# A change to a kernel

A Trainium2 kernel in raw Bass. Each change is traced through the code before it is run; then its result is given, and at the end why.

## The inputs

From the reference program:

~~~python
kernel_name = 'mk_adaln_ffn_d2_seqx_r8_5d6784'
~~~

The reference program's inputs, by name, type and shape:

~~~text
x: float32 [128, 32, 512]
cond_128: float32 [128, 128]
fside_S_0: float32 [32]
L0_cond_W0: float32 [128, 128]
L0_cond_b0: float32 [128]
L0_cond_W1: float32 [128, 128]
L0_cond_b1: float32 [128]
L0_cond_W2: float32 [128, 8]
L0_cond_b2: float32 [8]
L0_cond_weight: float32 [8, 32, 32, 1]
L0_cond_bias_k: float32 [8, 32]
L0_ffn_W_up: float32 [512, 512]
L0_ffn_gate_w: float32 [4, 512]
L0_ffn_expert_bias: float32 [4]
L0_ffn_lora_A: float32 [4, 8, 512]
L0_ffn_lora_B: float32 [4, 512, 8]
L1_cond_weight: float32 [32, 8, 9]
L1_cond_c_weight: float32 [32, 128]
L1_ffn_W_base: float32 [512, 512]
L1_ffn_b_base: float32 [512]
L1_ffn_W_gate: float32 [8, 512]
L1_ffn_A: float32 [8, 16, 512]
L1_ffn_B: float32 [8, 512, 16]
~~~

## The kernel

This version passes the check below. Parts that the changes do not touch are left out, as marked.

~~~python
from contextlib import ExitStack
import concourse.bass as bass
from concourse import mybir
ALU = mybir.AluOpType
ACT = mybir.ActivationFunctionType
AX_X = mybir.AxisListType.X
F32 = mybir.dt.float32
F32R = mybir.dt.float32r
U32 = mybir.dt.uint32
P = 128
B = 128
C = 32
H = 512
SPT = P // C
NT = B // SPT
NQ = 4
NM = H // NQ
KC = H // P
E0, R0 = 4, 8
Z0 = E0 * R0
E1, R1 = 8, 16
KATT = 8
TAPS = 9
GROUPS = 4
GC = C // GROUPS
NP = 8
NB = H // NP
PADB = NB + 1
GP = 2
CG = C // GP
WIN = 2 * NP
PADT = TAPS + 2 * (NP - 1)
HALF = H // 2
L0W = H + Z0 + E0
L1W = HALF + P + E1
XQ = 16 * SPT
EARLY = 4 * P
SOON = 5
REST = 3
LOWEST = -3.4028234663852886e38
def adaln_ffn(nc, x, cond, fside, W0, b0, W1, b1, W2, b2, wmix, bias_k, w_up, gate_w,
              ebias, lora_a, lora_b, wconv, wctx, w_base, b_base, w_gate, a1, bb1, out):
    x_rows = x.rearrange("b c h -> (b c) h")
    out_rows = out.rearrange("b c h -> (b c) h")
    rows_dram = nc.dram_tensor("agg_rows", [B * C], F32, kind="Internal").ap()
    mix_dram = nc.dram_tensor("agg_mix", [B, C * C], F32, kind="Internal").ap()
    with ExitStack() as ctx:
        def sb(name, shape, dt=F32):
            return ctx.enter_context(nc.sbuf_tensor(name, shape, dt))
        def sem(name):
            return ctx.enter_context(nc.semaphore(name))
        def bank(name, banks=1):
            return ctx.enter_context(nc.psum_tensor(name, [P, banks, 512], F32))
        ps_mix, ps_conv, ps_turn, ps_ct = (bank(n) for n in ("ps_mix", "ps_conv", "ps_turn", "ps_ct"))
        ps_up, ps_base = bank("ps_up", 2), bank("ps_base", 2)
        cond_s, W0_s, W1_s = sb("cond_s", [P, P]), sb("W0_s", [P, P]), sb("W1_s", [P, P])
        W2_s, b0_s, b1_s = sb("W2_s", [P, KATT]), sb("b0_s", [P, 1]), sb("b1_s", [P, 1])
        b2_s, fside_s = sb("b2_s", [P, KATT]), sb("fside_s", [P, GP])
        biask_s, wctx_s = sb("biask_s", [KATT, C]), sb("wctx_s", [C, P])
        wmix_s, wconv_s = sb("wmix_s", [C, KATT, C]), sb("wconv_s", [C, GC * TAPS])
        ebias_s, bbase_s = sb("ebias_s", [P, E0]), sb("bbase_s", [P, H])
        wup_raw, wbase_raw = sb("wup_raw", [P, NQ, H]), sb("wbase_raw", [P, KC, H])
        ga_raw, a1_raw, g1_raw = sb("ga_raw", [Z0 + E0, H]), sb("a1_raw", [P, H]), sb("g1_raw", [E1, H])
        lb_raw, b1m_raw = sb("lb_raw", [P, E0, NQ, R0]), sb("b1m_raw", [P, E1, NQ, R1])
        ident = sb("ident", [P, P])
        quad = sb("quad", [P, SPT])
        lane4 = sb("lane4", [P, SPT])
        tile_of = sb("tile_of", [P, NT])
        group_of, parity_of = sb("group_of", [C, GROUPS]), sb("parity_of", [C, GP])
        iota8, iota_e = sb("iota8", [P, E1]), sb("iota_e", [P, E0, R0])
        condT, wctxT = sb("condT", [P, P]), sb("wctxT", [P, GP, NP, CG])
        h1T, h2T = sb("h1T", [P, P]), sb("h2T", [P, P])
        lg, mx, negm = sb("lg", [P, KATT]), sb("mx", [P, 1]), sb("negm", [P, 1])
        ex, exsum, exrec = sb("ex", [P, KATT]), sb("exsum", [P, 1]), sb("exrec", [P, 1])
        att, attT = sb("att", [P, KATT]), sb("attT", [KATT, P])
        att_spread = sb("att_spread", [P, NT, KATT])
        agg_b = sb("agg_b", [P, C])
        biasT = sb("biasT", [P, GP, B])
        att_b = sb("att_b", [P, NT, KATT])
        wmix_t = sb("wmix_t", [P, C, KATT])
        rows = sb("rows", [P, B * C])
        up_hi, up_lo = sb("up_hi", [P, KC, L0W], F32R), sb("up_lo", [P, KC, L0W], F32R)
        base_hi = sb("base_hi", [P, NQ, 2, L1W], F32R)
        base_lo = sb("base_lo", [P, NQ, 2, L1W], F32R)
        lb_w, lb_tmp = sb("lb_w", [3 * Z0, H], F32R), sb("lb_tmp", [3 * Z0, H], F32R)
        b1_hi, b1_lo = sb("b1_hi", [P, H], F32R), sb("b1_lo", [P, H], F32R)
        base_p, a1_p, g1_p = sb("base_p", [P, KC, H]), sb("a1_p", [P, H]), sb("g1_p", [E1, H])
        taps = sb("taps", [C, GC, PADT])
        taps_q = sb("taps_q", [C, WIN, GP, GC, NP])
        conv_hi, conv_lo = sb("conv_hi", [P, GP, 2, P], F32R), sb("conv_lo", [P, GP, 2, P], F32R)
        wmix_rep = sb("wmix_rep", [C, KATT, SPT, C])
        lane_rep = sb("lane_rep", [P, SPT, C])
        lb_rep = sb("lb_rep", [P, NQ, 3, E0, R0])
        b1m_t = sb("b1m_t", [P, NQ, E1, R1])
        xt = sb("xt", [P, 2, H])
        prod, gsum = sb("prod", [P, C, KATT]), sb("gsum", [P, C])
        mix_w = sb("mix_w", [P, SPT, C])
        wk_s, mix_b = sb("wk_s", [KATT, C * C]), sb("mix_b", [B, C, C])
        mix_all = sb("mix_all", [P, NT, P])
        xtp = sb("xtp", [P, 2, H])
        beat = sb("beat", [P, 1])
        y32, y_hi, y_lo = sb("y32", [P, KC, P]), sb("y_hi", [P, KC, P], F32R), sb("y_lo", [P, KC, P], F32R)
        gl0, m80, ix0 = sb("gl0", [P, 8]), sb("m80", [P, 8]), sb("ix0", [P, 8], U32)
        zm = sb("zm", [P, 3, Z0])
        zT = sb("zT", [3 * Z0, P], F32R)
        x1s = sb("x1s", [P, NP, PADB])
        x1b = sb("x1b", [P, 2, H])
        xq = sb("xq", [P, GP, SPT, PADB])
        xq_hi, xq_lo = sb("xq_hi", [P, GP, SPT, PADB], F32R), sb("xq_lo", [P, GP, SPT, PADB], F32R)
        c32, c_hi, c_lo = sb("c32", [P, GP, SPT * NB]), sb("c_hi", [P, NQ, P], F32R), sb("c_lo", [P, NQ, P], F32R)
        m81, ix1 = sb("m81", [P, 8]), sb("ix1", [P, 8], U32)
        e2, den, erec = sb("e2", [P, 1]), sb("den", [P, 1]), sb("erec", [P, 1])
        r1, route = sb("r1", [P, E1]), sb("route", [P, E1])
        hw = sb("hw", [P, E1, R1])
        hT_hi, hT_lo = sb("hT_hi", [P, P], F32R), sb("hT_lo", [P, P], F32R)
        ot = sb("ot", [P, 2, H])
        in_cond, in_mlp = sem("in_cond"), [sem(f"in_mlp{n}") for n in range(3)]
# ... lines 118 to 141 left out
        prod_done, gsum_done, mixw_done = sem("prod_done"), sem("gsum_done"), sem("mixw_done")
        mix_done, y32_done, yhi_done, ylo_done = sem("mix_done"), sem("y32_done"), sem("yhi_done"), sem("ylo_done")
# ... lines 144 to 146 left out
        in_wk, mixb_done, mixb_ready, mixb_out, mix_in = (sem("in_wk"), sem("mixb_done"), sem("mixb_ready"),
                                                          sem("mixb_out"), sem("mix_in"))
        mix_zero, xtp_done = sem("mix_zero"), sem("xtp_done")
        lb_done, x1_done, x1b_done = sem("lb_done"), sem("x1_done"), sem("x1b_done")
        xqhi_done, xqlo_done, ct_done = sem("xqhi_done"), sem("xqlo_done"), sem("ct_done")
        conv_done, c32_done, chi_done, clo_done = sem("conv_done"), sem("c32_done"), sem("chi_done"), sem("clo_done")
# ... lines 153 to 159 left out
        def up_columns(w, q):
            return w[:, :, 0:H].rearrange("p k (j q m) -> p q k j m", j=2, q=NQ)[:, q]
# ... lines 162 to 166 left out
        LB_FILL = len(fills)
# ... lines 168 to 180 left out
        NF = len(fills)
# ... lines 182 to 190 left out
        def fill_bank(n, parts=P):
            _, _, cnt, width, hi, _ = fills[n]
            v = bank_of[n][0:parts, 0:cnt * width].rearrange("p (k d) -> p k d", k=cnt)
            if n == LB_FILL or n < NQ:
                v = v.rearrange("p k (j m) -> p k j m", j=2)
            elif len(hi.shape) == 4:
                v = v.rearrange("p (j k) d -> p j k d", j=2)
            return v
        def lora_columns(w):
            return w.rearrange("p (j q m) -> p q j m", j=2, q=NQ)
        def once(tile):
            return not isinstance(tile, int) or 0 <= tile < NT
        def soon(tile):
            return isinstance(tile, int) and tile < SOON
        def after(eng, sem, count):
            if not isinstance(count, int) or count > 0:
                eng.wait_ge(sem, count)
        FIRST, LAST = 4, NT - 2
        STEPS = NT + 2
        def iterate(eng, body):
            for i in range(FIRST):
                body(i, i % 2)
            with eng.Fori(FIRST // 2, LAST // 2) as pair:
                body(pair * 2, 0)
                body(pair * 2 + 1, 1)
            for i in range(LAST, STEPS):
                body(i, i % 2)
        def pair_count(i, par, off):
            return (i + (off - (par + off) % 2)) * 8 + 16
        def chunk_major(c, gp):
            return c[:].rearrange("m k (b g o) -> m g b k o", b=SPT, g=GP)[:, gp]
        def turned(gp):
            return ps_ct[:, 0, gp * HALF:(gp + 1) * HALF].rearrange("m (b k o) -> m b k o", b=SPT, k=KC)
        def conv_columns(w):
            return w[:].rearrange("k g b (p o) -> k (b p) g o", p=NP)
        def conv_turns():
            return ps_mix[:, 0].rearrange("k (s g o) -> k s g o", s=WIN, g=GP)
        def columns_of(x):
            return x.rearrange("p (m j r) -> p j r m", j=2, r=NQ)
        def shifted(j):
            return x1s[:, NQ:NP, 0:NB] if j == 0 else x1s[:, 0:NQ, 1:PADB]
        ps_of = (ps_conv, ps_mix)
        def mix_columns(half):
            return mix_b[:, :, half * C // 2:(half + 1) * C // 2].rearrange("b i o -> b o i")
        def move_x(eng, gp, b):
            eng.dma_start(xq[:, gp, b], x1s[b * C + gp * CG:b * C + (gp + 1) * CG]).then_inc(xq_in[gp], 16)
        block = ctx.enter_context(nc.Block())
        @block.sync
        def _(sp):
            def load_x(t, par):
                sp.dma_start(xt[:, par], x_rows[bass.ds(t * P, P), :]).then_inc(x_in[par], 16)
            def load_base(half):
                k2 = slice(half * KC // 2, (half + 1) * KC // 2)
                sp.dma_start(wbase_raw[:, k2], w_base.rearrange("(k p) h -> p k h", p=P)[:, k2])\
                    .then_inc(in_base[half], 16)
            sp.dma_start(cond_s[:], cond).then_inc(in_cond, 16)
            sp.dma_start(W0_s[:], W0).then_inc(in_mlp[0], 16)
# ... lines 248 to 254 left out
            for half in range(2):
                q2 = slice(half * NQ // 2, (half + 1) * NQ // 2)
                sp.dma_start(wup_raw[0:NB, q2], w_up.rearrange("(m j q) h -> j m q h", j=2, q=NQ)[0, :, q2])\
                    .then_inc(in_up[half], 16)
                if half == 0:
                    load_x(0, 0)
# ... lines 261 to 266 left out
            sp.wait_ge(rows_out, 16)
            sp.dma_start(rows[:, 0:EARLY], rows_dram[0:EARLY].partition_broadcast(P)).then_inc(rows_in[0], 16)
            load_x(1, 1)
            sp.dma_start(g1_raw[:], w_gate).then_inc(in_gate, 16)
            sp.dma_start(ebias_s[:], ebias.partition_broadcast(P)).then_inc(in_rows, 16)
            for g in range(GP):
                sp.dma_start(fside_s[:, g:g + 1], fside.rearrange("(g o a) -> g o a", g=GP, a=1)[g].unsqueeze(0)
                             .to_broadcast([NP, CG, 1])).then_inc(in_fside, 16)
            sp.dma_start(a1_raw[:], a1.rearrange("e r d -> (e r) d")).then_inc(in_a1, 16)
            sp.dma_start(bbase_s[:], b_base.partition_broadcast(P)).then_inc(in_rows, 16)
            def body(i, par):
                if once(i):
                    if not isinstance(i, int) or i + 2 < NT:
                        if isinstance(i, int) and i == 0:
                            sp.wait_ge(xtp_done, 1)
                        sp.wait_ge(ylo_done, i + 1)
                        load_x(i + 2, par)
                    sp.wait_ge(x1_done, 2 * (i + 1))
                    for gp in range(GP):
                        for b in range(SPT // 2 + gp):
                            move_x(sp, gp, b)
                if isinstance(i, int) and i < REST:
                    part = (B * C - EARLY) // REST
                    cols = slice(EARLY + i * part, B * C if i == REST - 1 else EARLY + (i + 1) * part)
                    sp.dma_start(rows[:, cols], rows_dram[cols].partition_broadcast(P)).then_inc(rows_in[1], 16)
                if isinstance(i, int) and i == 1:
                    sp.wait_ge(mixb_ready, 2)
                    sp.dma_start(mix_dram, mix_b[:].rearrange("b i o -> b (i o)")).then_inc(mixb_out, 16)
                if isinstance(i, int) and i in (2, 3):
                    if i == 2:
                        sp.wait_ge(mixb_out, 16)
                        sp.wait_ge(mix_zero, 1)
                    for s in range((i - 2) * SPT // 2, (i - 1) * SPT // 2):
                        rows_s = slice(s * C, (s + 1) * C)
                        sp.dma_start(mix_all[rows_s, :, rows_s],
                                     mix_dram.rearrange("(t s) (i o) -> s i t o", s=SPT, o=C)[s]).then_inc(mix_in, 16)
                if once(i - 2):
                    sp.wait_ge(out_done, (i - 1) * 2)
                    sp.dma_start(out_rows[bass.ds((i - 2) * P, P), :], ot[:, par]).then_inc(stored[par], 16)
            iterate(sp, body)
            for par in range(2):
                sp.wait_ge(stored[par], 16 * (NT // 2))
        @block.gpsimd
        def _(pool):
            pool.memset(ident[:], 0.0).then_inc(ident_zero, 1)
            pool.wait_ge(ident_zero, 1)
            pool.affine_select(out=ident[:], in_=ident[:], compare_op=ALU.not_equal, fill=1.0, base=0,
                               pattern=[[-1, P]], channel_multiplier=1).then_inc(ident_ready, 1)
            pool.dma_start(ga_raw[0:Z0], lora_a.rearrange("e r h -> (e r) h")).then_inc(in_small0, 16)
            pool.dma_start(ga_raw[Z0:Z0 + E0], gate_w).then_inc(in_small0, 16)
            for j in range(2):
                pool.dma_start(lb_raw[j * NB:(j + 1) * NB].rearrange("m e q r -> m e (q r)"),
                               lora_b.rearrange("e (m j q) r -> j m e (q r)", j=2, q=NQ)[j]).then_inc(in_small0, 16)
            pool.dma_start(wconv_s[:], wconv.rearrange("o i k -> o (i k)")).then_inc(in_conv, 16)
            pool.iota(iota8[:], [[1, E1]], base=0, channel_multiplier=0,
                      allow_small_or_imprecise_dtypes=True).then_inc(consts_ready, 1)
            pool.iota(iota_e[:], [[1, E0], [0, R0]], base=0, channel_multiplier=0,
                      allow_small_or_imprecise_dtypes=True).then_inc(consts_ready, 1)
            pool.memset(x1s[:], 0.0).then_inc(consts_ready, 1)
            pool.memset(mix_all[:], 0.0).then_inc(mix_zero, 1)
            def make_prod(t):
                after(pool, gsum_done, t * 2)
                pool.tensor_tensor(prod[:], wmix_t[:], att_b[:, bass.ds(t, 1), :].to_broadcast([P, C, KATT]),
                                   ALU.mult).then_inc(prod_done, 1)
            def order_x(t, par):
                pool.tensor_copy(xtp[:, par].rearrange("p (j r m) -> p j r m", j=2, r=NQ), columns_of(xt[:, par]))\
                    .then_inc(xtp_done, 1)
# ... lines 334 to 343 left out
            def order_rows(to, w, done):
                for half in range(2):
                    cols = slice(half * HALF, (half + 1) * HALF)
                    cp = pool.tensor_copy(to[:, cols].rearrange("d (a k m) -> d a k m", a=2, k=NQ),
                                          w[:, cols].rearrange("d (m k a) -> d a k m", a=2, k=NQ))
                cp.then_inc(done, 1)
            pool.wait_ge(in_base[0], 16)
            for dc in range(KC // 2):
                order_rows(base_p[:, dc], wbase_raw[:, dc], basep_ready)
            pool.wait_ge(y32_done, 1)
            pool.wait_ge(yhi_done, 1)
            pool.tensor_tensor(y_lo[:], y32[:], y_hi[:], ALU.subtract).then_inc(ylo_done, 1)
            make_prod(2)
            pool.wait_ge(in_base[1], 16)
# ... lines 358 to 367 left out
            def body(i, par):
                if once(i - 1):
# ... lines 370 to 380 left out
                    for j in range(2):
                        pool.tensor_tensor(columns_of(x1b[:, 1 - par])[:, j], shifted(j), columns_of(bbase_s[:])[:, j],
                                           ALU.add).then_inc(x1b_done, 1)
                if isinstance(i, int) and i + 3 < SOON:
                    make_prod(i + 3)
# ... lines 386 to 389 left out
                if once(i + 1):
                    pool.wait_ge(y32_done, i + 2)
                    pool.wait_ge(yhi_done, i + 2)
                    pool.tensor_tensor(y_lo[:], y32[:], y_hi[:], ALU.subtract).then_inc(ylo_done, 1)
            iterate(pool, body)
        @block.scalar
        def _(act):
            for half in range(2):
                q2 = slice(half * NQ // 2, (half + 1) * NQ // 2)
                act.dma_start(wup_raw[NB:P, q2], w_up.rearrange("(m j q) h -> j m q h", j=2, q=NQ)[1, :, q2])\
                    .then_inc(in_up[half], 16)
            act.wait_ge(ident_ready, 1)
            act.activation(h1T[:, 0:1], ident[:, 0:1], ACT.Gelu).then_inc(table_loaded, 1)
            act.wait_ge(in_mlp[0], 32)
            act.wait_ge(mlp_done, 1)
            act.wait_ge(table_loaded, 1)
            act.activation(h1T[:], ps_mix[:, 0, 0:P], ACT.Gelu, bias=b0_s[:, 0:1]).then_inc(gelu_done, 1)
            act.wait_ge(in_mlp[1], 32)
            act.wait_ge(mlp_done, 2)
            act.activation(h2T[:], ps_mix[:, 0, 0:P], ACT.Gelu, bias=b1_s[:, 0:1]).then_inc(gelu_done, 1)
            act.activation(ex[:, 0:1], ident[:, 0:1], ACT.Exp).then_inc(table_loaded, 1)
            def high_part(n):
                act.wait_ge(fill_done, n + 1)
                if n == LB_FILL:
                    v = fill_bank(n, 3 * Z0)
                    act.activation(lora_columns(lb_w[0:2 * Z0]), v[0:2 * Z0], ACT.Copy).then_inc(fill_hi, 1)
                    act.activation(lora_columns(lb_tmp[2 * Z0:]), v[2 * Z0:], ACT.Copy).then_inc(fill_hi, 1)
                else:
                    act.activation(fills[n][4], fill_bank(n), ACT.Copy).then_inc(fill_hi, 1)
            def x_high(i, gp):
                act.wait_ge(xq_in[gp], i * XQ)
                after(act, conv_done, 2 * i - 3 + gp)
                act.activation(xq_hi[:, gp], xq[:, gp], ACT.Copy).then_inc(xqhi_done, 1)
            def z_high(t):
                act.wait_ge(zt_done, t + 1)
                act.activation(zT[:], ps_turn[0:3 * Z0, 0, 0:P], ACT.Copy).then_inc(zhi_done, 1)
            def conv_out(t):
                act.wait_ge(conv_done, 2 * t + 1)
                after(act, ct_done, 2 * t - 1)
                for b in range(SPT):
                    cols = slice(b * NB, (b + 1) * NB)
                    act.activation(c32[:, 0, cols], ps_of[0][:, 0, cols], ACT.Identity,
                                   bias=biasT[:, 0, bass.ds(t * SPT + b, 1)]).then_inc(c32_done, 1)
            def y_high(t):
                act.wait_ge(y32_done, t + 1)
                act.activation(y_hi[:], y32[:], ACT.Copy).then_inc(yhi_done, 1)
            act.wait_ge(att_step, 3)
            act.wait_ge(table_loaded, 2)
# ... lines 438 to 450 left out
            def body(i, par):
# ... lines 452 to 458 left out
                if once(i - 2):
                    act.wait_ge(ht_done, i - 1)
                    act.activation(hT_hi[:], ps_turn[:, 0, 0:P], ACT.Copy).then_inc(hthi_done, 1)
                if isinstance(i, int) and i == 0:
                    high_part(NF1)
# ... lines 464 to 490 left out
        def _(dve):
# ... lines 492 to 500 left out
            dve.wait_ge(masks_ready, 4)
            dve.tensor_tensor(parity_of[:], group_of[:, 0:GP], group_of[:, GP:GROUPS], ALU.add).then_inc(masks_ready, 1)
            dve.memset(gl0[:], LOWEST).then_inc(masks_ready, 1)
            dve.memset(taps[:], 0.0).then_inc(taps_zero, 1)
            def low_part(n):
                dve.wait_ge(fill_hi, n + 1 + (n >= LB_FILL))
                if n == LB_FILL:
                    dve.tensor_tensor(lora_columns(lb_w[2 * Z0:]), fill_bank(n, 3 * Z0)[2 * Z0:],
                                      lora_columns(lb_tmp[2 * Z0:]), ALU.subtract).then_inc(fill_lo, 1)
                else:
                    dve.tensor_tensor(fills[n][5], fill_bank(n), fills[n][4], ALU.subtract).then_inc(fill_lo, 1)
            def mix_sums(t, half):
                if half == 0:
                    dve.wait_ge(prod_done, t + 1)
                    after(dve, mixw_done, t * 2)
                o2 = slice(half * C // 2, (half + 1) * C // 2)
                dve.tensor_reduce(gsum[:, o2], prod[:, o2], AX_X, ALU.add).then_inc(gsum_done, 1)
            def mix_blocks(t, half):
                if half == 0:
                    dve.wait_ge(gsum_done, t * 2 + 2)
                    after(dve, mix_done, t)
                b2 = slice(half * SPT // 2, (half + 1) * SPT // 2)
                dve.tensor_tensor(mix_w[:, b2], gsum[:].unsqueeze(1).to_broadcast([P, SPT // 2, C]),
                                  quad[:, b2].unsqueeze(2).to_broadcast([P, SPT // 2, C]), ALU.mult)\
                    .then_inc(mixw_done, 1)
            def y_sum(t):
                if isinstance(t, int) and t == EARLY // P:
                    dve.wait_ge(rows_in[1], 16 * REST)
                dve.wait_ge(mix_done, t + 1)
                after(dve, ylo_done, t)
                dve.tensor_tensor(y32[:], ps_mix[:, 0].rearrange("p (k r) -> p k r", k=KC),
                                  rows[:, bass.ds(t * P, P)].unsqueeze(1).to_broadcast([P, KC, P]),
                                  ALU.add).then_inc(y32_done, 1)
            dve.wait_ge(cond_turned, 1)
            dve.tensor_copy(condT[:], ps_mix[:, 0, 0:P]).then_inc(cond_copied, 1)
            dve.wait_ge(in_mix, 16)
            dve.tensor_copy(wmix_rep[:], wmix_s[:].unsqueeze(2).to_broadcast([C, KATT, SPT, C]))\
                .then_inc(wmix_copied, 1)
            dve.wait_ge(masks_ready, 6)
            dve.tensor_copy(lane_rep[:], lane4[:].unsqueeze(2).to_broadcast([P, SPT, C])).then_inc(lane_copied, 1)
            dve.wait_ge(in_mlp[2], 32)
            dve.wait_ge(mlp_done, 3)
            dve.tensor_tensor(lg[:], ps_mix[:, 0, 0:KATT], b2_s[:], ALU.add).then_inc(att_step, 1)
            dve.wait_ge(att_step, 1)
            dve.reduce_max(mx[:], lg[:], AX_X).then_inc(att_step, 1)
            dve.wait_ge(att_step, 2)
            dve.tensor_scalar(negm[:], mx[:], -1.0, None, ALU.mult).then_inc(att_step, 1)
            dve.wait_ge(exp_done, 1)
            dve.reciprocal(exrec[:], exsum[:]).then_inc(att_step, 1)
            dve.wait_ge(att_step, 4)
            dve.tensor_scalar(att[:], ex[:], exrec[:, 0:1], None, ALU.mult).then_inc(att_step, 1)
            dve.wait_ge(att_step, 5)
            dve.wait_ge(masks_ready, 6)
            dve.tensor_tensor(att_spread[:], tile_of[:].unsqueeze(2).to_broadcast([P, NT, KATT]),
                              att[:].unsqueeze(1).to_broadcast([P, NT, KATT]), ALU.mult)\
                .then_inc(spread_ready, 1)
            dve.wait_ge(att_turned, 1)
            dve.tensor_copy(attT[:], ps_mix[0:KATT, 0, 0:P]).then_inc(attT_copied, 1)
            dve.wait_ge(in_conv, 16)
            dve.wait_ge(taps_zero, 1)
            dve.tensor_copy(taps[:, :, NP - 1:NP - 1 + TAPS], wconv_s[:].rearrange("o (i k) -> o i k", k=TAPS))\
                .then_inc(taps_ready, 1)
            dve.wait_ge(aggb_done, 1)
            dve.tensor_copy(agg_b[:], ps_mix[:, 0, 0:C]).then_inc(aggb_ready, 1)
            dve.wait_ge(wmix_turned, 1)
            dve.tensor_copy(wmix_t[:], ps_ct[:, 0, 0:KATT * C].rearrange("p (k o) -> p o k", k=KATT))\
# ... lines 567 to 577 left out
            dve.tensor_copy(wctxT[:], ps_conv[:, 0, 0:C].rearrange("p (g o) -> p g o", g=GP).unsqueeze(2)
                            .to_broadcast([P, GP, NP, CG])).then_inc(wctx_copied, 1)
            low_part(2)
            dve.wait_ge(rows_in[0], 16)
# ... lines 582 to 586 left out
            dve.tensor_tensor(biasT[:], ps_conv[:, 0, 0:GP * B].rearrange("p (g b) -> p g b", g=GP),
                              fside_s[:].unsqueeze(2).to_broadcast([P, GP, B]), ALU.add).then_inc(ctx_ready, 1)
            dve.wait_ge(convhi_ready, 1)
            dve.tensor_tensor(conv_columns(conv_lo), conv_turns(), conv_columns(conv_hi), ALU.subtract)\
# ... lines 591 to 594 left out
            def turned_low(t):
                dve.wait_ge(hthi_done, t + 1)
                dve.tensor_tensor(hT_lo[:], ps_turn[:, 0, 0:P], hT_hi[:], ALU.subtract).then_inc(htlo_done, 1)
            def x1_sum(t, par):
                if isinstance(t, int) and t == 0:
                    dve.wait_ge(consts_ready, 3)
                after(dve, xq_in[0], t * XQ)
                after(dve, xq_in[1], t * XQ)
                after(dve, x1b_done, 2 * t)
                dve.wait_ge(xtp_done, t + 1)
                for j in range(2):
                    dve.wait_ge(lb_done, 2 * t + j + 1)
                    dve.tensor_tensor(shifted(j), ps_up[:, j, 0:HALF].rearrange("p (r m) -> p r m", r=NQ),
                                      xtp[:, par, j * HALF:(j + 1) * HALF].rearrange("p (r m) -> p r m", r=NQ),
                                      ALU.add).then_inc(x1_done, 1)
            def z_low(t):
                dve.wait_ge(zhi_done, t + 1)
                dve.tensor_tensor(zT[Z0:2 * Z0], ps_turn[Z0:2 * Z0, 0, 0:P], zT[Z0:2 * Z0], ALU.subtract)\
                    .then_inc(zT_ready, 1)
            def conv_sum(t):
                dve.wait_ge(conv_done, 2 * t + 2)
                after(dve, ct_done, 2 * t)
                dve.tensor_tensor(c32[:, 1].rearrange("p (b m) -> p b m", b=SPT),
                                  ps_of[1][:, 0, 0:HALF].rearrange("p (b m) -> p b m", b=SPT),
                                  biasT[:, 1, bass.ds(t * SPT, SPT)].unsqueeze(2).to_broadcast([P, SPT, NB]),
                                  ALU.add).then_inc(c32b_done, 1)
            def turn_c(t, gp):
                if gp == 0:
                    after(dve, clo_done, 2 * t)
                if gp == 0:
                    dve.wait_ge(c32_done, (t + 1) * SPT)
                else:
                    dve.wait_ge(c32b_done, t + 1)
                dve.transpose(ps_ct[:, 0, gp * HALF:(gp + 1) * HALF], c32[:, gp]).then_inc(ct_done, 1)
            def out_sum(i, par, j):
                if j == 0:
                    dve.wait_ge(delta_done, i - 1)
                    dve.wait_ge(x1b_done, 2 * (i - 1))
                    after(dve, stored[par], pair_count(i, par, -4))
                dve.tensor_tensor(ot[:, par, j * HALF:(j + 1) * HALF], ps_base[:, j, 0:HALF],
                                  x1b[:, par, j * HALF:(j + 1) * HALF], ALU.add).then_inc(out_done, 1)
            G1 = 5
            G0 = 3
            slots = ps_base[:, 0, L1W:L1W + E1]
            def body(i, par):
                if once(i - 2):
                    t = i - 2
                    logits = ps_base[:, 0, HALF + P:L1W]
                    dve.wait_ge(basegate_done, t + 1)
                    if soon(i + 1):
                        mix_blocks(i + 1, 0)
                    else:
                        dve.memset(beat[:], 0.0)
                    dve.max(m81[:], logits).then_inc(m81_ready, 1)
                    dve.wait_ge(m81_ready, t + 1)
                    if soon(i + 1):
                        mix_blocks(i + 1, 1)
                    else:
                        dve.memset(beat[:], 0.0)
                    dve.max_index(ix1[:], m81[:], logits).then_inc(gate1_step, 1)
                    dve.wait_ge(e2_ready, t + 1)
                    dve.tensor_scalar(den[:], e2[:], 1.0, None, ALU.add).then_inc(gate1_step, 1)
                    dve.wait_ge(gate1_step, t * G1 + 1)
                    dve.scalar_tensor_tensor(r1[:], slots, ix1[:, 1:2], e2[:].to_broadcast([P, E1]),
                                             ALU.is_equal, ALU.mult).then_inc(gate1_step, 1)
                    dve.wait_ge(gate1_step, t * G1 + 2)
                    dve.reciprocal(erec[:], den[:]).then_inc(gate1_step, 1)
                    dve.wait_ge(gate1_step, t * G1 + 3)
                    dve.scalar_tensor_tensor(route[:], slots, ix1[:, 0:1], r1[:], ALU.is_equal, ALU.add)\
                        .then_inc(gate1_step, 1)
                    dve.wait_ge(gate1_step, t * G1 + 5)
                    after(dve, ht_done, t)
                    dve.scalar_tensor_tensor(
                        hw[:], ps_base[:, 0, HALF:HALF + P].rearrange("p (e r) -> p e r", r=R1),
                        erec[:, 0:1], route[:].unsqueeze(2).to_broadcast([P, E1, R1]),
                        ALU.mult, ALU.mult).then_inc(hw_done, 1)
                elif soon(i + 1):
                    mix_blocks(i + 1, 0)
                    mix_blocks(i + 1, 1)
                if once(i):
                    dve.wait_ge(upgate_done, i + 1)
                    dve.tensor_tensor(gl0[:, 0:E0], ps_up[:, 1, HALF + Z0:HALF + Z0 + E0], ebias_s[:], ALU.add)\
                        .then_inc(gate0_step, 1)
                    dve.wait_ge(gate0_step, i * G0 + 1)
# ... lines 679 to 711 left out
                if once(i - 1):
                    dve.wait_ge(chi_done, i * 2)
                    for gp in range(GP):
                        dve.tensor_tensor(chunk_major(c_lo, gp), turned(gp), chunk_major(c_hi, gp), ALU.subtract)\
                            .then_inc(clo_done, 1)
                if once(i - 2):
                    out_sum(i, par, 1)
                if once(i + 1):
                    y_sum(i + 1)
                if isinstance(i, int) and i == 0:
                    for n in range(NF1 + 2, NF):
                        low_part(n)
                    dve.wait_ge(mixb_done, 2)
                    dve.tensor_copy(mix_columns(1), ps_turn[:, 0].rearrange("b (o i) -> b o i", i=C))\
                        .then_inc(mixb_ready, 1)
                    dve.wait_ge(consts_ready, 1)
                    dve.wait_ge(fill_lo, NF)
                    dve.tensor_copy(slots, iota8[:]).then_inc(slots_ready, 1)
            iterate(dve, body)
        @block.tensor
        def _(pe):
            pe.wait_ge(ident_ready, 1)
            def fill(n):
                load, blocks, cnt, width, _, _ = fills[n]
                pe.wait_ge(*load)
                if bank_free[n]:
                    pe.wait_ge(*bank_free[n])
                for k, src in enumerate(blocks):
                    rows_in_, cols = src.shape[0], width
                    outp = 3 * Z0 if n == LB_FILL else P
                    mm = pe.transpose(bank_of[n][0:outp, k * cols:(k + 1) * cols], src,
                                      ident[0:rows_in_, 0:rows_in_])
                mm.then_inc(fill_done, 1)
            pe.wait_ge(in_cond, 16)
            pe.transpose(ps_mix[:, 0, 0:P], cond_s[:], ident[:]).then_inc(cond_turned, 1)
            pe.wait_ge(in_mlp[0], 32)
            pe.wait_ge(cond_copied, 1)
            pe.matmul(ps_mix[:, 0, 0:P], W0_s[:], condT[:], start=True, stop=True).then_inc(mlp_done, 1)
            pe.wait_ge(in_mlp[1], 32)
            pe.wait_ge(gelu_done, 1)
            pe.matmul(ps_mix[:, 0, 0:P], W1_s[:], h1T[:], start=True, stop=True).then_inc(mlp_done, 1)
            pe.wait_ge(in_mlp[2], 32)
            pe.wait_ge(gelu_done, 2)
            pe.matmul(ps_mix[:, 0, 0:KATT], h2T[:], W2_s[:], start=True, stop=True).then_inc(mlp_done, 1)
            pe.wait_ge(wmix_copied, 1)
            for k in range(KATT):
                mm = pe.transpose(ps_ct[:, 0, k * C:(k + 1) * C],
                                  wmix_rep[:, k].rearrange("o b i -> o (b i)"), ident[0:C, 0:C])
            mm.then_inc(wmix_turned, 1)
            pe.wait_ge(att_step, 5)
            pe.transpose(ps_mix[0:KATT, 0, 0:P], att[:], ident[:]).then_inc(att_turned, 1)
            pe.wait_ge(in_bias, 16)
            pe.wait_ge(attT_copied, 1)
            pe.matmul(ps_mix[:, 0, 0:C], attT[:], biask_s[:], start=True, stop=True).then_inc(aggb_done, 1)
            pe.wait_ge(spread_ready, 1)
            pe.wait_ge(lane_copied, 1)
            pe.matmul(ps_conv[:, 0, 0:NT * KATT], lane_rep[:].rearrange("p j o -> p (j o)"),
                      att_spread[:].rearrange("p t k -> p (t k)"), start=True, stop=True)\
                .then_inc(attb_done, 1)
            def up_half(t, j, cols, done, turn=None):
                into = ps_up[:, j, 0:cols.stop - cols.start]
                for k in range(KC):
# ... lines 774 to 780 left out
                for k in range(KC):
                    mm = pe.matmul(into, y_lo[:, k], up_hi[:, k, cols], start=False,
                                   stop=(k == KC - 1), skip_group_check=True)
                mm.then_inc(done, 1)
            def conv(t, gp, turn=None):
                pe.wait_ge(xqhi_done, 2 * t + gp + 1)
# ... lines 787 to 790 left out
                for n, (rhs, w) in enumerate(((xq_hi, conv_hi), (xq_hi, conv_lo), (xq_lo, conv_hi))):
# ... lines 792 to 795 left out
                    for part in range(2):
                        mm = pe.matmul(ps_of[gp][:, 0, 0:HALF], w[:, gp, part], rhs[:, gp, :, part:part + NB],
                                       start=(n == 0 and part == 0), stop=(n == 2 and part == 1),
                                       skip_group_check=True)
                mm.then_inc(conv_done, 1)
            def turn_hw(t):
                pe.wait_ge(hw_done, t + 1)
                pe.wait_ge(zT_ready, t + 2 if once(t + 1) else NT)
                pe.transpose(ps_turn[:, 0, 0:P], hw[:].rearrange("p e r -> p (e r)"), ident[:])\
                    .then_inc(ht_done, 1)
            def turn_z(t):
                pe.wait_ge(z_ready, t + 1)
                after(pe, htlo_done, t - 1)
                after(pe, zT_ready, t)
                pe.transpose(ps_turn[0:3 * Z0, 0, 0:P],
                             zm[:].rearrange("p a z -> p (a z)"),
                             ident[:]).then_inc(zt_done, 1)
            def lora_delta(t):
                pe.wait_ge(zT_ready, t + 1)
                for j in range(2):
                    pe.matmul(ps_up[:, j, 0:HALF], zT[:], lb_w[:, j * HALF:(j + 1) * HALF],
                              start=False, stop=True, skip_group_check=True).then_inc(lb_done, 1)
            def mix(t, par):
                pe.wait_ge(x_in[par], pair_of_x(t, par))
                if isinstance(t, int) and t < SOON:
                    pe.wait_ge(mixw_done, (t + 1) * 2)
                    weights = mix_w[:].rearrange("p b o -> p (b o)")
                else:
                    weights = mix_all[:, bass.ds(t, 1), :].rearrange("p t o -> p (t o)")
                if isinstance(t, int) and t == 1:
                    pe.wait_ge(conv_ready, 1)
                if once(t - 2):
                    pe.wait_ge(c32b_done, t - 1)
                for k in range(KC):
                    mm = pe.matmul(ps_mix[:, 0, k * P:(k + 1) * P], xt[:, par, k * P:(k + 1) * P], weights,
                                   start=True, stop=True)
                mm.then_inc(mix_done, 1)
            def pair_of_x(t, par):
                return (t - par) * 8 + 16
            fill(0)
            fill(1)
            pe.wait_ge(in_ctx, 16)
            pe.wait_ge(attb_ready, 1)
            pe.transpose(ps_conv[:, 0, 0:C], wctx_s[:], ident[0:C, 0:C]).then_inc(wctx_turned, 1)
            fill(2)
            pe.wait_ge(aggb_ready, 1)
            mix(0, 0)
            pe.wait_ge(wctx_copied, 1)
            for gp in range(GP):
                mm = pe.matmul(ps_conv[:, 0, gp * B:(gp + 1) * B], wctxT[:, gp].rearrange("c p o -> c (p o)"), condT[:],
                               start=True, stop=True)
            mm.then_inc(ctx_done, 1)
            for n in range(3, NF1):
                fill(n)
            pe.wait_ge(taps_ready, 1 + GP)
            pe.wait_ge(y32_done, 1)
            for part in range(2):
                for p in range(NP):
                    s = part * NP + p
                    mm = pe.transpose(ps_mix[:, 0, s * C:(s + 1) * C],
                                      taps_q[:, part * NP + NP - 1 - p].rearrange("o g i q -> o (g i q)"),
                                      ident[0:C, 0:C])
            mm.then_inc(conv_turned, 1)
            pe.wait_ge(fill_lo, LB_FILL)
            def body(i, par):
# ... lines 861 to 889 left out
                if once(i - 2):
                    pe.wait_ge(hthi_done, i - 1)
                    for n, (lhs, w) in enumerate(((hT_hi, b1_hi), (hT_hi, b1_lo), (hT_lo, b1_hi))):
                        if n == 2:
                            pe.wait_ge(htlo_done, i - 1)
                        for j in range(2):
                            mm = pe.matmul(ps_base[:, j, 0:HALF], lhs[:], w[:, j * HALF:(j + 1) * HALF],
                                           start=False, stop=(n == 2), skip_group_check=True)
                    mm.then_inc(delta_done, 1)
                if once(i + 1):
                    mix(i + 1, 1 - par)
                if isinstance(i, int) and i == 0:
                    for n in range(NF2, NF):
                        fill(n)
                    pe.wait_ge(in_wk, 16)
                    pe.wait_ge(fill_lo, NF2)
                    for half, to in enumerate((ps_conv, ps_turn)):
                        pe.matmul(to[:, 0], attT[:], wk_s[:, half * H:(half + 1) * H], start=True, stop=True)\
                            .then_inc(mixb_done, 1)
                if once(i - 1):
                    for j, width, done in ((0, L1W, basegate_done), (1, HALF, base_done)):
                        after(pe, out_done, (i - 2) * 2 + 1 + j)
                        for q in range(NQ):
                            if j == 0 and q == 0:
                                pe.wait_ge(chi_done, 2 * i)
                            for w in (base_hi, base_lo):
                                pe.matmul(ps_base[:, j, 0:width], c_hi[:, q], w[:, q, j, 0:width],
                                          start=(q == 0 and w is base_hi), stop=False, skip_group_check=True)
                        if j == 0:
                            pe.wait_ge(clo_done, 2 * i)
                        for q in range(NQ):
                            mm = pe.matmul(ps_base[:, j, 0:width], c_lo[:, q], base_hi[:, q, j, 0:width],
                                           start=False, stop=(q == NQ - 1), skip_group_check=True)
                        mm.then_inc(done, 1)
                if isinstance(i, int) and i == FIRST - 1:
                    pe.wait_ge(mix_in, 16 * SPT)
            iterate(pe, body)
_INS = ['x', 'cond_128', 'fside_S_0', 'L0_cond_W0', 'L0_cond_b0', 'L0_cond_W1', 'L0_cond_b1', 'L0_cond_W2',
        'L0_cond_b2', 'L0_cond_weight', 'L0_cond_bias_k', 'L0_ffn_W_up', 'L0_ffn_gate_w', 'L0_ffn_expert_bias',
        'L0_ffn_lora_A', 'L0_ffn_lora_B', 'L1_cond_weight', 'L1_cond_c_weight', 'L1_ffn_W_base',
        'L1_ffn_b_base', 'L1_ffn_W_gate', 'L1_ffn_A', 'L1_ffn_B']
def kernel(**inputs):
    import numpy as _np
    import concourse.bacc as _bacc
    from concourse import mybir as _mybir
    from concourse.bass_utils import run_bass_kernel_spmd as _run
    nc = _bacc.Bacc("TRN2", target_bir_lowering=False, num_devices=1)
    arrays, args = {}, []
    for name in _INS:
        a = _np.ascontiguousarray(inputs[name])
        arrays[f"in_{name}"] = a
        args.append(nc.dram_tensor(f"in_{name}", a.shape, _mybir.dt.from_np(a.dtype), kind="ExternalInput").ap())
    out = nc.dram_tensor("out_x", (B, C, H), F32, kind="ExternalOutput")
    adaln_ffn(nc, *args, out.ap())
    return _run(nc, [arrays], core_ids=[0]).results[0]["out_x"]
~~~

## The check

Each version is built for the chip and then run in the instruction-level simulator with its race detector on. The run must end, and the outputs must be finite and agree with the reference within bounds. A version can fail by a data race, a semaphore race, a deadlock, NaN or inf, wrong values, a read of memory that it has not written, or a refusal by the build. The simulator fills memory that was never written with NaN and refuses most reads of bytes that still belong to an earlier tile.

## Change 1, to the kernel above

~~~diff
--- before.py
+++ after.py
@@ -36,6 +36,7 @@
 XQ = 16 * SPT
 EARLY = 4 * P
 SOON = 5
+WHOLE = 2
 REST = 3
 LOWEST = -3.4028234663852886e38
 def adaln_ffn(nc, x, cond, fside, W0, b0, W1, b1, W2, b2, wmix, bias_k, w_up, gate_w,
@@ -51,7 +52,8 @@
             return ctx.enter_context(nc.semaphore(name))
         def bank(name, banks=1):
             return ctx.enter_context(nc.psum_tensor(name, [P, banks, 512], F32))
-        ps_mix, ps_conv, ps_turn, ps_ct = (bank(n) for n in ("ps_mix", "ps_conv", "ps_turn", "ps_ct"))
+        ps_pair, ps_turn, ps_ct = bank("ps_pair", 2), bank("ps_turn"), bank("ps_ct")
+        ps_mix, ps_conv = ps_pair[:, 0:1], ps_pair[:, 1:2]
         ps_up, ps_base = bank("ps_up", 2), bank("ps_base", 2)
         cond_s, W0_s, W1_s = sb("cond_s", [P, P]), sb("W0_s", [P, P]), sb("W1_s", [P, P])
         W2_s, b0_s, b1_s = sb("W2_s", [P, KATT]), sb("b0_s", [P, 1]), sb("b1_s", [P, 1])
@@ -96,7 +98,7 @@
         prod, gsum = sb("prod", [P, C, KATT]), sb("gsum", [P, C])
         mix_w = sb("mix_w", [P, SPT, C])
         wk_s, mix_b = sb("wk_s", [KATT, C * C]), sb("mix_b", [B, C, C])
-        mix_all = sb("mix_all", [P, NT, P])
+        mix_all, mix_s = sb("mix_all", [P, NT, P // 2]), sb("mix_s", [P, P // 2])
         xtp = sb("xtp", [P, 2, H])
         beat = sb("beat", [P, 1])
         y32, y_hi, y_lo = sb("y32", [P, KC, P]), sb("y_hi", [P, KC, P], F32R), sb("y_lo", [P, KC, P], F32R)
@@ -298,7 +300,7 @@
                         sp.wait_ge(mix_zero, 1)
                     for s in range((i - 2) * SPT // 2, (i - 1) * SPT // 2):
                         rows_s = slice(s * C, (s + 1) * C)
-                        sp.dma_start(mix_all[rows_s, :, rows_s],
+                        sp.dma_start(mix_all[rows_s, :, s % 2 * C:(s % 2 + 1) * C],
                                      mix_dram.rearrange("(t s) (i o) -> s i t o", s=SPT, o=C)[s]).then_inc(mix_in, 16)
                 if once(i - 2):
                     sp.wait_ge(out_done, (i - 1) * 2)
@@ -523,14 +525,24 @@
                 dve.tensor_tensor(mix_w[:, b2], gsum[:].unsqueeze(1).to_broadcast([P, SPT // 2, C]),
                                   quad[:, b2].unsqueeze(2).to_broadcast([P, SPT // 2, C]), ALU.mult)\
                     .then_inc(mixw_done, 1)
+            def mix_pick(t, half):
+                cols = slice(half * C, (half + 1) * C)
+                dve.tensor_copy(mix_s[:, cols], mix_all[:, bass.ds(t, 1), cols].rearrange("p t o -> p (t o)"))\
+                    .then_inc(mixw_done, 1)
             def y_sum(t):
                 if isinstance(t, int) and t == EARLY // P:
                     dve.wait_ge(rows_in[1], 16 * REST)
                 dve.wait_ge(mix_done, t + 1)
                 after(dve, ylo_done, t)
-                dve.tensor_tensor(y32[:], ps_mix[:, 0].rearrange("p (k r) -> p k r", k=KC),
-                                  rows[:, bass.ds(t * P, P)].unsqueeze(1).to_broadcast([P, KC, P]),
-                                  ALU.add).then_inc(y32_done, 1)
+                if isinstance(t, int) and t < WHOLE:
+                    mixed = ps_mix[:, 0].rearrange("p (k r) -> p k r", k=KC)
+                    dve.tensor_tensor(y32[:], mixed, rows[:, t * P:(t + 1) * P].unsqueeze(1).to_broadcast([P, KC, P]),
+                                      ALU.add).then_inc(y32_done, 1)
+                else:
+                    mixed = ps_pair[:, :, 0:HALF].rearrange("p s (k r) -> p k s r", k=KC)
+                    dve.tensor_tensor(y32[:].rearrange("p k (s r) -> p k s r", s=2), mixed,
+                                      rows[:, bass.ds(t * P, P)].rearrange("p (s r) -> p s r", s=2).unsqueeze(1)
+                                      .to_broadcast([P, KC, 2, P // 2]), ALU.add).then_inc(y32_done, 1)
             dve.wait_ge(cond_turned, 1)
             dve.tensor_copy(condT[:], ps_mix[:, 0, 0:P]).then_inc(cond_copied, 1)
             dve.wait_ge(in_mix, 16)
@@ -643,12 +655,16 @@
                     dve.wait_ge(basegate_done, t + 1)
                     if soon(i + 1):
                         mix_blocks(i + 1, 0)
+                    elif once(i + 1):
+                        mix_pick(i + 1, 0)
                     else:
                         dve.memset(beat[:], 0.0)
                     dve.max(m81[:], logits).then_inc(m81_ready, 1)
                     dve.wait_ge(m81_ready, t + 1)
                     if soon(i + 1):
                         mix_blocks(i + 1, 1)
+                    elif once(i + 1):
+                        mix_pick(i + 1, 1)
                     else:
                         dve.memset(beat[:], 0.0)
                     dve.max_index(ix1[:], m81[:], logits).then_inc(gate1_step, 1)
@@ -727,6 +743,8 @@
                     dve.wait_ge(consts_ready, 1)
                     dve.wait_ge(fill_lo, NF)
                     dve.tensor_copy(slots, iota8[:]).then_inc(slots_ready, 1)
+                if isinstance(i, int) and i == FIRST - 1:
+                    dve.wait_ge(mix_in, 16 * SPT)
             iterate(dve, body)
         @block.tensor
         def _(pe):
@@ -817,18 +835,24 @@
                               start=False, stop=True, skip_group_check=True).then_inc(lb_done, 1)
             def mix(t, par):
                 pe.wait_ge(x_in[par], pair_of_x(t, par))
-                if isinstance(t, int) and t < SOON:
-                    pe.wait_ge(mixw_done, (t + 1) * 2)
-                    weights = mix_w[:].rearrange("p b o -> p (b o)")
-                else:
-                    weights = mix_all[:, bass.ds(t, 1), :].rearrange("p t o -> p (t o)")
+                pe.wait_ge(mixw_done, (t + 1) * 2)
+                weights = mix_w[:].rearrange("p b o -> p (b o)")
                 if isinstance(t, int) and t == 1:
                     pe.wait_ge(conv_ready, 1)
                 if once(t - 2):
                     pe.wait_ge(c32b_done, t - 1)
+                if once(t - 2):
+                    pe.wait_ge(c32_done, (t - 1) * SPT)
                 for k in range(KC):
-                    mm = pe.matmul(ps_mix[:, 0, k * P:(k + 1) * P], xt[:, par, k * P:(k + 1) * P], weights,
-                                   start=True, stop=True)
+                    if isinstance(t, int) and t < WHOLE:
+                        mm = pe.matmul(ps_mix[:, 0, k * P:(k + 1) * P], xt[:, par, k * P:(k + 1) * P], weights,
+                                       start=True, stop=True)
+                    else:
+                        for s in range(2):
+                            half = slice(s * P // 2, (s + 1) * P // 2)
+                            w2 = weights[half, half] if soon(t) else mix_s[half]
+                            mm = pe.matmul(ps_pair[:, s, k * P // 2:(k + 1) * P // 2],
+                                           xt[half, par, k * P:(k + 1) * P], w2, start=True, stop=True)
                 mm.then_inc(mix_done, 1)
             def pair_of_x(t, par):
                 return (t - par) * 8 + 16
@@ -921,8 +945,6 @@
                             mm = pe.matmul(ps_base[:, j, 0:width], c_lo[:, q], base_hi[:, q, j, 0:width],
                                            start=False, stop=(q == NQ - 1), skip_group_check=True)
                         mm.then_inc(done, 1)
-                if isinstance(i, int) and i == FIRST - 1:
-                    pe.wait_ge(mix_in, 16 * SPT)
             iterate(pe, body)
 _INS = ['x', 'cond_128', 'fside_S_0', 'L0_cond_W0', 'L0_cond_b0', 'L0_cond_W1', 'L0_cond_b1', 'L0_cond_W2',
         'L0_cond_b2', 'L0_cond_weight', 'L0_cond_bias_k', 'L0_ffn_W_up', 'L0_ffn_gate_w', 'L0_ffn_expert_bias',
~~~

### Trace

**Step 1. The hunks in order.**
- `WHOLE = 2` is a new constant.
- `ps_mix` and `ps_conv` become slices 0 and 1 of one two-bank tensor, `ps_pair`.
- `mix_all` shrinks to `[P, NT, 64]`, and `mix_s` `[P, 64]` is new.
- The SP copies into `mix_all` use columns `s % 2 * C` onward.
- `mix_pick` is new on VectorE. It copies half of `mix_all[:, t]` to `mix_s` and raises `mixw_done`.
- `y_sum` reads both banks for t >= 2.
- The VectorE body calls `mix_pick` where `beat` memsets stood.
- The wait for `mix_in` moves from TensorE to VectorE.
- `mix` always waits `mixw_done`, adds a wait on `c32_done`, and splits t >= 2 into K=64 matmuls over two banks.

**Step 2. PSUM allocation and names.** The banks are 2 + 1 + 1 + 2 + 2 = 8, as many as a partition has. `ps_pair[:, 0:1]` keeps a middle dimension of size 1, so `ps_mix[:, 0, 0:P]`, `ps_of[gp][:, 0, 0:HALF]` and `to[:, 0]` keep their meaning. The lines that define `bank_of` are left out, but its printed use indexes a two-dimensional view, which such a slice supplies too.

**Step 3. Does the compact layout hold the right blocks?** For s = 0..3 the destination rows are 32s..32s+31, with columns 0:32, 32:64, 0:32 and 32:64. Rows 0..63 hold blocks 0 and 1 as a 64 x 64 block diagonal, and rows 64..127 hold blocks 2 and 3. The off-diagonal blocks come from `pool.memset(mix_all[:], 0.0)`, which SP awaits through `mix_zero`. All bytes are written before a read, provided `mix_in` is awaited.

**Step 4. Is `mix_in` awaited before `mix_pick`, and without a cycle?** Four copies give 64, which equals `16 * SPT`. VectorE waits at the end of body(3). The first `mix_pick` has argument i + 1 = 5 in body(4), because `soon` is false for a loop expression and for i = 3 `soon(4)` is true.

In body(3) SP needs `ylo_done` 4 and `x1_done` 8 before its last two copies. The first follows `y_sum(3)` in VectorE body(2). The second needs `x1_sum(3)`, whose call is in left-out lines of the `once(i)` branch, before the end of the body. `out_done` comes after the copies in SP's body. The printed lines give no cycle.

**Step 5. Counts on `mixw_done`.** Tiles 0 to 4 give two each from `mix_blocks`, so 10. Bodies 4 to 30 run `mix_pick` for tiles 5 to 31, 27 x 2 = 54. The total is 64. `mix(31)` waits (31+1)*2 = 64; `mix(5)` waits 12, which is 10 plus both halves for tile 5. In body(31) `once(32)` is false, so `beat` is used. Every increment comes from VectorE in order, so no wait can be met by a foreign increment.

**Step 6. Can `mix_pick(t)` overwrite `mix_s` while `mix(t-1)` still reads it?** `mix_pick` has no wait of its own. The preceding body ends with `y_sum(t-1)`, whose `dve.wait_ge(mix_done, t + 1)` reads, for that argument, `mix_done >= t`. That is the completion of `mix(t-1)`, on the same queue, ahead of the copy. For t = 5 the body(3) call `y_sum(4)` does this, although `mix(4)` reads `mix_w` anyway. That line closes the question.

**Step 7. The matmuls.** For t >= 2, `xt[half, par, k*P:(k+1)*P]` is 64 x 128, `w2` is 64 x 64, and the output is 128 x 64 at columns k*64 of bank s. The last column is 256, within 512. For t = 2..4 `weights[half, half]` is the diagonal quarter of `mix_w`, and both operands start at partition 0 or 64. The Trainium skill's tiling part allows 0/32/64/96 as row starts.

Row tiles of one tiling mode can run at the same time, and two of them writing one bank and quadrant with no order between them collide. Here row tile 0 writes only bank 0 and row tile 64 only bank 1. Each matmul has `start=True, stop=True` and accumulates nothing, so bits cleared between columns do no harm. The skill also states that matmuls complete in program order, so the single increment on the last one covers all eight.

**Step 8. May `mix(t)` overwrite bank 1, which holds conv's gp 0 result?** In body i, t = i + 1. The last conv there is for tile i - 1 = t - 2, read by `conv_out(t-2)`, which raises `c32_done` to (t-1)*4. The added `pe.wait_ge(c32_done, (t - 1) * SPT)` asks exactly that. For t = 2 it asks 4; for t = 31, 120. Bank 0's reader, `conv_sum(t-2)`, is covered by `c32b_done` t - 1. Tiles 0 and 1 stay in bank 0, so prologue users of `ps_conv` and the `mixb` matmul are untouched.

Could the added wait deadlock? `conv_out(i-1)` needs `conv_done` from the conv and `ct_done` of the tile before. VectorE's `turn_c` needs `c32_done`, and `chi_done` i*2 is awaited in VectorE's body before `y_sum(i+1)`. So the old order already put that copy ahead of anything that needs `mix(i+1)`. No cycle appears.

**Step 9. May the next conv overwrite bank 1 before `y_sum(i+1)` has read it?** Conv for tile i, gp 0, runs in body i + 1. Its printed wait, `xqhi_done`, follows `x1_sum(i)`; the printed lines do not show whether it also implies `y_sum(i+1)`. The body order and part of `conv` and `up_half` are left out. `up_half(i+1)` multiplies `y_lo`, which Pool makes after `y32_done`; once TensorE has passed that dependency, bank 1 is free as well. Gp 1 into bank 0 already required the same order. Whether gp 0 comes behind it is not in the printed lines, so this stays a residual doubt rather than a finding.

**Step 10. The split `y_sum`.** The source is `p k s r` with steps 64, 512, 1 and counts 4, 2, 64, three free dimensions, as in the `clo_done` subtraction. One input is PSUM and the other SBUF, within the one-PSUM-input rule. Element (k, s, r) lands at y32 column s*64 + r of chunk k, the channel row order used before. `rows` is split as (s r) likewise. Tiles 0 and 1 use the whole form in both `mix` and `y_sum`, so the two sides agree at t = 1 and t = 2.

**Step 11. VectorE neighbours.** `mix_pick` touches only `mix_all` and `mix_s`, so `max` and `max_index` keep their own waits. The unconditional wait in `mix` for t < 5 is unchanged. SBUF shrinks by 32*64*4 = 8192 bytes and grows by 256 bytes per partition.

**Step 12. Weighing.** Counts, layout, shapes and bank sharing all agree. The riskiest new access is `mix` writing bank 1 over conv's result, closed by the wait on `c32_done`. The return direction rests on `up_half` preceding conv. The forecast is a pass.

Verdict before the run: it passes the check (chance of passing: 82 in 100).

### Result

The version passed the check. It also gave the right result on a Trainium2 chip.

## Why change 1 passed

A near version failed with a data race:

~~~text
RaceCondition: Single-core race (core 0)
READ(mix_all) without proper synchronization with prior op WRITE(mix_all) that updates mix_in to 16, but this READ only waited on mix_in >= 0. The prior op is SDMA packets on HWDGE queue of SP (qSPDynamicHW) engines 0,1,2,3,4,5,6,7,8,9,10,11,12,13,14,15 (#47 on engine 0).
Prior Instruction I-111 :  SP DMACopy wait:S[mix_zero]>=1 out=[dt.float32@mix_all_set:[[2048, 32], [64, 32], [1, 32]]] in=[dt.float32@agg_mix_set:[[32, 32], [4096, 32], [1, 32]]] queue=qSPDynamicHW mode=Copy oob_is_err=True cce_op=AluOpType.bypass single_packet=False ant_dge_precooked=True  update:S[mix_in]+=16
[cut]
~~~

From that version to this one:

~~~diff
--- before.py
+++ after.py
@@ -527,6 +527,4 @@
                     .then_inc(mixw_done, 1)
             def mix_pick(t, half):
-                if isinstance(t, int) and t == SOON and half == 0:
-                    dve.wait_ge(mix_in, 16 * SPT)
                 cols = slice(half * C, (half + 1) * C)
                 dve.tensor_copy(mix_s[:, cols], mix_all[:, bass.ds(t, 1), cols].rearrange("p t o -> p (t o)"))\
@@ -746,4 +744,6 @@
                     dve.wait_ge(fill_lo, NF)
                     dve.tensor_copy(slots, iota8[:]).then_inc(slots_ready, 1)
+                if isinstance(i, int) and i == FIRST - 1:
+                    dve.wait_ge(mix_in, 16 * SPT)
             iterate(dve, body)
         @block.tensor
~~~

The riskiest access is the new VectorE read of `mix_all` in `mix_pick`. Four SP copies fill that buffer and raise `mix_in` to 64. The change removes the `mix_in` wait from TensorE, so VectorE must wait itself.

The first pick is tile 5, in body(4). That body lies inside `eng.Fori(FIRST // 2, LAST // 2)`, where `i` is a loop expression. The wait stands at the end of body(3), `if isinstance(i, int) and i == FIRST - 1`, where `i` is a Python integer. It is therefore built, and it precedes every `mix_pick` on the same queue.

The near version put the wait inside `mix_pick` behind `isinstance(t, int) and t == SOON and half == 0`. Integer arguments reach `mix_pick` only from body(30), as t = 31. Tile 5 arrives as an expression, so the wait was never emitted. The message agrees: the READ of `mix_all` "only waited on mix_in >= 0" against I-111, an SP DMACopy that takes `mix_in` to 16. The cut message does not print the reader; likely it is the copy in `mix_pick`.

The deciding rule, from the code, is that a guard needing a Python integer builds nothing for a loop expression. The DMA page of the Trainium skill adds that only the full increment shows that the data has landed. The version also gave the right result on a chip.

The trace in hindsight. The forecast was right. Step 4 decided it: `mix_in` reaches 64, VectorE waits at the end of body(3), and the first pick is tile 5 in body(4). Recounted, 10 + 54 = 64 increments of `mixw_done`, the waits of 4 and 120 on `c32_done`, and the 8192 bytes taken off `mix_all` (256 of them given back to `mix_s`) all hold.

Step 4 rested partly on the left-out call of `x1_sum`, and step 9 on left-out parts of `body`, `conv` and `up_half`. In the simulator the pass settles step 9's open doubt, since no race was reported between the next gp 0 conv and `y_sum` over bank 1. It also settles that the moved wait closes no cycle there.

To carry over. When a wait moves to another engine in a kernel that peels the first trips off a runtime loop, check that its guard is true for a trip where the index is a Python integer, and that this trip precedes the first read on that engine.
